# A change to a kernel

A Trainium2 kernel in raw Bass. Each change is traced through the code before it is run; then its result is given, and at the end why.

## The inputs

From the reference program:

~~~python
kernel_name = 'mk_macaron_d1_jaxref_r8_1f7a91'
~~~

The reference program's inputs, by name, type and shape:

~~~text
L0_attn_x: float32 [1, 2048, 128]
L0_attn_in_proj_w: float32 [128, 288]
L0_attn_conv_w: float32 [4, 1, 288]
L0_attn_conv_b: float32 [288]
L0_attn_theta: float32 [1, 1, 32, 4, 4]
L0_attn_decay_slopes: float32 [28]
L0_attn_anchor_slopes: float32 [4]
L0_attn_score_scale: float32 [32]
L0_attn_deriv_logits: float32 [3]
L0_attn_norm_scale: float32 [32]
L0_attn_W_re: float32 [16, 4]
L0_attn_W_im: float32 [16, 4]
L0_attn_out_proj_w: float32 [128, 128]
L0_ffn_gate_w: float32 [8, 128]
L0_ffn_gate_b: float32 [8]
L0_ffn_w1: float32 [8, 512, 128]
L0_ffn_b1: float32 [8, 512]
L0_ffn_w2: float32 [8, 128, 512]
L0_ffn_b2: float32 [8, 128]
~~~

## The kernel

This version passes the check below. Parts that the changes do not touch are left out, as marked.

~~~python
from contextlib import ExitStack
import numpy as np
import concourse.bass as bass
from concourse import mybir
F32 = mybir.dt.float32
BF16 = mybir.dt.bfloat16
I32 = mybir.dt.int32
ALU = mybir.AluOpType
ACT = mybir.ActivationFunctionType
AX = mybir.AxisListType
P = 128
L = 2048
D = 128
NT = L // P
GT = 4
NG = NT // GT
CH = GT * P
E = 8
HID = 512
HC = HID // P
NBLK = NT + E - 1
RING = 4
LEAD = 3
TURNS = (NBLK - LEAD - RING) // RING
K = 32
H = D // K
M = 4
A = 4
CK = 4
PAD = CK - 1
TOTAL = 2 * D + K
EPS = 1e-5
ROUND = 12582912.0
# ... lines 34 to 36 left out
S_DIV = 1.0 / (2.0 * H * M)
class Steps:
    def __init__(self, engine, semaphore):
        self.engine, self.semaphore, self.count = engine, semaphore, 0
    def did(self, instruction):
        self.count += 1
        instruction.then_inc(self.semaphore, 1)
    def wait(self):
        self.engine.wait_ge(self.semaphore, self.count)
    def then(self, instruction):
        self.did(instruction)
        self.wait()
def build(nc, x, gate_w, gate_b, w1, b1, w2, b2, in_w, conv_w, conv_b, theta, score_par, deriv,
          norm_scale, w_reim, out_w, out):
    with ExitStack() as ctx:
        def sb(name, shape, dt=F32):
            return ctx.enter_context(nc.sbuf_tensor(name, shape, dt))
        def pb(name, shape=(P, 512), dt=F32):
            return ctx.enter_context(nc.psum_tensor(name, list(shape), dt))
        def sem(name):
            return ctx.enter_context(nc.semaphore(name))
        sorted_rows = nc.dram_tensor("sorted_rows", (NBLK * P, D), F32, kind="Internal").ap()
        slot_rows = nc.dram_tensor("slot_rows", (NBLK * P, D), F32, kind="Internal").ap()
        sorted_v = sorted_rows.rearrange("(b p) d -> p b d", p=P)
# ... lines 61 to 69 left out
        cbv_sb = sb("cbv_sb", [P, 2])
        th_sb = sb("th_sb", [P, M])
        sp_sb = sb("sp_sb", [P, CK + 3])
        dl_sb = sb("dl_sb", [P, 3])
        dmix = sb("dmix", [P, 8])
        ns_sb = sb("ns_sb", [P, 2, M])
        wri_sb = sb("wri_sb", [P, 2, M, H])
        wbd_sb = sb("wbd_sb", [P, 2 * M, K, H])
        ow_sb = sb("ow_sb", [P, D])
        ident = sb("ident", [P, P])
        head_mask = sb("head_mask", [P, K])
        before = sb("before", [P, P], BF16)
        ones_b = sb("ones_b", [P, P], BF16)
        first_tile = sb("first_tile", [P, E, NT])
        rev_e = sb("rev_e", [P, E])
        ones_e = sb("ones_e", [P, E])
# ... lines 86 to 91 stand in the diff
        anchor = sb("anchor", [P, 4])
        head_i = sb("head_i", [P, 1], I32)
        xr = sb("xr", [P, NT, D])
        xn = sb("xn", [P, NT, D])
        yg = sb("yg", [P, NT, D])
        rows = sb("rows", [P, RING, D])
        res = sb("res", [P, NBLK, D])
        st = sb("st", [P, NT, 6])
        ln = sb("ln", [P, 8, NT])
# ... lines 101 to 106 left out
        cmp_b = sb("cmp_b", [1, NBLK, E])
        exp_f = sb("exp_f", [1, NBLK])
        exp_i = sb("exp_i", [1, NBLK], I32)
        xT = sb("xT", [P, PAD + L])
        xsT = sb("xsT", [P, 2, P])
        hb = sb("hb", [P, 2, HID])
        hT = sb("hT", [P, 2, HID])
        zs = sb("zs", [P, PAD + CH])
# ... lines 115 to 132 stand in the diff
        p_a = pb("p_a")
        p_b = pb("p_b")
        p_c = pb("p_c")
        p_d = pb("p_d")
        p_y = pb("p_y")
# ... lines 138 to 143 stand in the diff
        SQS = p_m[:, 3 * P:4 * P]
        s_x = [sem(f"s_x{g}") for g in range(NG)]
        s_small = sem("s_small")
# ... lines 147 to 149 left out
        s_zero = sem("s_zero")
# ... lines 151 to 158 left out
        th_ready = sem("th_ready")
        pre_dve = sem("pre_dve")
        pre_act = sem("pre_act")
        xn_ready = sem("xn_ready")
        xt_done = sem("xt_done")
        xT_ready = sem("xT_ready")
# ... lines 165 to 170 left out
        xsT_ready = sem("xsT_ready")
        h_done = sem("h_done")
        hb_ready = sem("hb_ready")
        th_done = sem("th_done")
        hT_ready = sem("hT_ready")
        y_done = sem("y_done")
# ... lines 177 to 182 stand in the diff
        pw_ready = sem("pw_ready")
        zv_done = sem("zv_done")
        zg_done = sem("zg_done")
        pwp_done = sem("pwp_done")
# ... lines 187 to 193 stand in the diff
        cos_ready = sem("cos_ready")
        g_ready = sem("g_ready")
        im_ready = sem("im_ready")
        re_ready = sem("re_ready")
        re_sums = sem("re_sums")
        im_sums = sem("im_sums")
        dmx_ready = sem("dmx_ready")
        sq_ready = sem("sq_ready")
        w_done = sem("w_done")
        sq_done = sem("sq_done")
        rs_ready = sem("rs_ready")
        rsp_done = sem("rsp_done")
        yt_ready = sem("yt_ready")
        o_done = sem("o_done")
# ... lines 208 to 213 left out
        def _(sp):
            x_v = x.rearrange("(n p) d -> p n d", p=P)
            out_v = out.rearrange("(n p) d -> p n d", p=P)
            for g in range(NG):
                sp.dma_start(xr[:, GT * g:GT * (g + 1), :], x_v[:, GT * g:GT * (g + 1), :]).then_inc(s_x[g], 16)
            for dst, src in ((gw_sb[:, :], gate_w), (gb_sb[:, :], gate_b.broadcast_to([P, E])),
                             (inw_sb[:, :], in_w),
                             (cw_sb[:, :, :].rearrange("p a b -> p (a b)"), conv_w.broadcast_to([P, CK * 2 * D])),
                             (cbv_sb[:, 0:1], conv_b[:, 0:D].rearrange("a p -> p a")),
                             (cbv_sb[:, 1:2], conv_b[:, D:2 * D].rearrange("a p -> p a")),
                             (th_sb[:, :], theta), (sp_sb[:, :], score_par),
                             (dl_sb[:, :], deriv.broadcast_to([P, 3])),
                             (ns_sb[:, :, :], norm_scale), (wri_sb[:, :, :, :], w_reim),
# ... lines 227 to 233 stand in the diff
            sp.dma_start(b2_sb[:, :, :].rearrange("p e d -> p (e d)"), b2.broadcast_to([P, E * D])).then_inc(s_b, 16)
            def blocks(f):
                b0 = NBLK * f
                def load(b, r):
                    sp.dma_start(rows[:, r % RING, :], sorted_v[:, bass.ds(b, 1), :].rearrange("p a d -> p (a d)")).then_inc(s_rows[r % RING], 16)
                def store(b):
                    sp.wait_ge(yb_ready, b + b0 + 1)
                    sp.dma_start(slot_v[:, bass.ds(b, 1), :], res[:, bass.ds(b, 1), :]).then_inc(s_store, 16)
                def turn(b, r):
                    sp.wait_ge(tx_done, b + b0 - RING + 1)
                    load(b, r)
                    if r > RING:
                        store(b - RING - 1)
                sp.wait_ge(s_scat, 16 * NT * (f + 1))
# ... lines 248 to 254 left out
                for b in range(NBLK - RING - 1, NBLK):
# ... lines 256 to 258 left out
            for g in range(NG):
                sp.wait_ge(x_ready, 2 * NG + g + 1)
                sp.dma_start(out_v[:, GT * g:GT * (g + 1), :], xr[:, GT * g:GT * (g + 1), :]).then_inc(s_out, 16)
            sp.wait_ge(s_out, 16 * NG)
        @block.gpsimd
        def _(pool):
            steps = Steps(pool, pool_step)
            g_ = nc.gpsimd
# ... lines 267 to 272 stand in the diff
            steps.did(g_.memset(first_tile[:, :, :], 1.0))
            steps.did(g_.memset(ones_e[:, :], 1.0))
            steps.did(g_.memset(carry[:, :, :], 0.0))
            steps.did(g_.memset(xT[:, 0:PAD], 0.0))
            steps.did(g_.iota(rev_e[:, :], pattern=[[-1, E]], base=E, channel_multiplier=0, allow_small_or_imprecise_dtypes=True))
            steps.did(g_.iota(blk_no[:, :], pattern=[[1, NBLK]], base=0, channel_multiplier=0, allow_small_or_imprecise_dtypes=True))
            steps.did(g_.iota(head_i[:, :], pattern=[[0, 1]], base=0, channel_multiplier=1))
            steps.did(g_.memset(expand[:, :], 1.0))
            steps.wait()
            steps.did(g_.affine_select(out=ident[:, :], in_=ident[:, :], compare_op=ALU.not_equal, fill=1.0, base=0,
                                       pattern=[[-1, P]], channel_multiplier=1))
            steps.did(g_.affine_select(out=before[:, :], in_=before[:, :], compare_op=ALU.is_ge, fill=0.0, base=-1,
# ... lines 285 to 288 left out
            g_.affine_select(out=head_mask[:, :], in_=head_mask[:, :], compare_op=ALU.is_ge, fill=0.0, base=H - 1,
                             pattern=[[H, K]], channel_multiplier=-1).then_inc(const_ready, 1)
# ... lines 291 to 300 left out
            g_.tensor_scalar(th_sb[:, :], th_sb[:, :], float(1 / (2 * np.pi)), 0.0, ALU.mult, ALU.add).then_inc(th_ready, 1)
# ... lines 302 to 308 left out
            def scatter(f):
                pool.wait_ge(slot_ready, f + 1)
                if f == 0:
                    pool.wait_ge(s_zero, 16)
                for n in range(NT):
                    g_.indirect_dma_start(out=sorted_rows[:, :], out_offset=bass.IndirectOffsetOnAxis(ap=slot_i[:, n:n + 1], axis=0),
                                          in_=xn[:, n, :], in_offset=None).then_inc(s_scat, 16)
            def gather(f):
                pool.wait_ge(s_store, 16 * NBLK * (f + 1))
                if f:
                    pool.wait_ge(x_ready, NG)
                for n in range(NT):
# ... lines 321 to 349 stand in the diff
        def _(act):
            steps = Steps(act, act_step)
            def to_free(q):
                g = q % NG
                act.wait_ge(xt_done, q + 1)
                nc.scalar.copy(xT[:, PAD + CH * g:PAD + CH * (g + 1)], p_t[:, :]).then_inc(xT_ready, 1)
            for g in range(NG):
                to_free(g)
            act.wait_ge(pre_dve, 1)
            nc.scalar.activation(ln1[:, 1:2], ln1[:, 0:1], ACT.Exp, scale=-1.0).then_inc(pre_act, 1)
            act.wait_ge(pre_dve, 2)
            nc.scalar.activation(dl_sb[:, :], dl_sb[:, :], ACT.Exp).then_inc(pre_act, 1)
            act.wait_ge(pre_dve, 3)
            nc.scalar.activation(tw[:, :], pos[:, :], ACT.Exp, scale=ln1[:, 0:1]).then_inc(pre_act, 1)
            def blocks(f):
# ... lines 365 to 376 stand in the diff
                copy_x(1, 1)
                for b in range(LEAD):
                    copy_x(b + 2, b + 2)
# ... lines 380 to 384 left out
                for b in range(NBLK - RING, NBLK):
                    if b + 2 < NBLK:
                        copy_x(b + 2, b + 2)
                    relu(b, b)
# ... lines 389 to 403 stand in the diff
                    act.wait_ge(im_ready, c)
# ... lines 405 to 411 stand in the diff
                    act.wait_ge(sq_done, c)
                act.wait_ge(re_sums, M * (c + 1))
                nc.scalar.activation(sq[:, 0:M, :], num[:, 0:M, :], ACT.Square).then_inc(sq_ready, 1)
                act.wait_ge(dmx_ready, c + 1)
                nc.scalar.activation(sq[:, 2 * M, :], dmx, ACT.Square, scale=float(np.sqrt(EPS / S_DIV / H))).then_inc(sq_ready, 1)
                act.wait_ge(im_sums, M * (c + 1))
                nc.scalar.activation(sq[:, M:2 * M, :], num[:, M:2 * M, :], ACT.Square).then_inc(sq_ready, 1)
            blocks(0)
# ... lines 420 to 456 stand in the diff
                g = q % NG
                pe.wait_ge(xT_ready, q + 1)
                if q >= 2 * NG:
                    pe.wait_ge(slot_ready, 1)
                for n in range(GT * g, GT * (g + 1)):
                    last = mm(LOG[:, n, :], xT[:, PAD + P * n:PAD + P * (n + 1)], gw_sb[:, :], start=True, stop=True)
                last.then_inc(lg_done, 1)
            def ranks(f):
                pe.wait_ge(oh_ready, f + 1)
                oh_v = oh[:, :, :].rearrange("p e n -> p (e n)")
                mm(p_m[:, P:2 * P], before[:, :], oh_v, start=True, stop=True)
                mm(p_m[:, 2 * P:3 * P], ones_b[:, :], oh_v, start=True, stop=True).then_inc(rank_done, 1)
            def blocks(f):
                b0 = NBLK * f
# ... lines 471 to 491 stand in the diff
                def expert_out(b, r, e):
                    pe.wait_ge(hT_ready, b + b0 + 1)
                    if r + b0 >= 2:
                        pe.wait_ge(yb_ready, b + b0 - 1)
                    for j in range(HC):
                        last = mm(p_ys[r % 2][:, 0:P], hT[:, r % 2, P * j:P * (j + 1)],
                                  w2_sb[:, bass.ds(e, 1), j, :].rearrange("p a d -> p (a d)"),
                                  start=(j == 0), stop=(j == HC - 1))
                    last.then_inc(y_done, 1)
# ... lines 501 to 523 left out
                for b in range(NBLK - RING, NBLK):
                    if b + 1 < NBLK:
                        e_h = expert(b + 1)
                    if b + 2 < NBLK:
                        turn_x(b + 2, b + 2)
                    if b + 1 < NBLK:
                        hidden(b + 1, b + 1, e_h)
                    e_y = expert(b - 1)
# ... lines 532 to 539 stand in the diff
            def project_values(c):
                if c >= 1:
                    pe.wait_ge(val_ready, c)
                for j in range(CK):
                    last = mm(p_a[:, :], cw_sb[:, j, 0:D], xT[:, CH * c + j:CH * c + j + CH], start=(j == 0), stop=(j == CK - 1))
                last.then_inc(zv_done, 1)
            def project_gates(c):
                if c >= 1:
                    pe.wait_ge(gate_ready, c)
                for j in range(CK):
                    last = mm(p_b[:, :], cw_sb[:, j, D:2 * D], xT[:, CH * c + j:CH * c + j + CH], start=(j == 0), stop=(j == CK - 1))
                last.then_inc(zg_done, 1)
# ... lines 552 to 595 stand in the diff
                turn(q)
                logits(q)
            ranks(0)
            blocks(0)
            turn(NG)
            turn(NG + 1)
# ... lines 602 to 633 stand in the diff
        def _(dve):
            steps = Steps(dve, dve_step)
            v = nc.vector
            ts, tt, stt = v.tensor_scalar, v.tensor_tensor, v.scalar_tensor_tensor
            def over(ap, n):
                return ap.rearrange("p (a m) -> p a m", a=1).broadcast_to([ap.shape[0], n, ap.shape[1]])
            def each(ap, n):
                return ap.rearrange("p (m a) -> p m a", a=1).broadcast_to([ap.shape[0], ap.shape[1], n])
            def rsqrt(y, a, t):
                steps.then(ts(y.bitcast(I32), a.bitcast(I32), -0.5, RSQRT_SEED, ALU.mult, ALU.add))
                for _ in range(3):
                    steps.then(stt(t, y, -0.5, y, ALU.mult, ALU.mult))
                    steps.then(tt(t, t, a, ALU.mult))
                    steps.then(stt(y, t, 1.5, y, ALU.add, ALU.mult))
            def half_sum(g, f):
# ... lines 649 to 679 stand in the diff
                steps.then(tt(by_token, LOG, over(gb_sb[:, :], NT), ALU.add))
                steps.then(v.tensor_reduce(mx[:, :], by_token, AX.X, ALU.max))
                steps.then(tt(rt[:, 0, :, :], lg[:, :, :], over(mx[:, :], E), ALU.is_equal))
                steps.then(tt(rt[:, 0, :, :], rt[:, 0, :, :], each(rev_e[:, :], NT), ALU.mult))
                steps.then(v.tensor_reduce(mx[:, :], rt[:, 0, :, :].rearrange("p e n -> p n e"), AX.X, ALU.max))
                tt(oh[:, :, :], rt[:, 0, :, :], over(mx[:, :], E), ALU.is_equal).then_inc(oh_ready, 1)
                dve.wait_ge(rank_done, f + 1)
                steps.then(v.tensor_tensor_scan(rt[:, 1, :, :].rearrange("p e n -> p (e n)"),
                                                first_tile[:, :, :].rearrange("p e n -> p (e n)"),
                                                p_m[:, 2 * P:3 * P], 0.0, ALU.mult, ALU.add))
                steps.did(tt(rt[:, 0, :, :], rt[:, 1, :, :], TOT, ALU.subtract))
                steps.then(ts(re8[:, 0, :], rt[:, 1, :, NT - 1], 1.0 / P, 0.5 - 1.0 / (2 * P), ALU.mult, ALU.add))
                steps.did(tt(rt[:, 0, :, :], rt[:, 0, :, :], RANK, ALU.add))
                steps.then(ts(re8[:, 0, :], re8[:, 0, :], ROUND_POS, ROUND_POS, ALU.add, ALU.subtract))
                steps.then(v.tensor_tensor_scan(re8[:, 1, :], ones_e[:, :], re8[:, 0, :], 0.0, ALU.mult, ALU.add))
                steps.did(tt(cmp_b[:, :, :], each(blk_no[:, :], E), over(re8[0:1, 1, :], NBLK), ALU.is_ge))
                steps.then(tt(re8[:, 2, :], re8[:, 1, :], re8[:, 0, :], ALU.subtract))
                steps.then(stt(rt[:, 0, :, :], each(re8[:, 2, :], NT), float(P), rt[:, 0, :, :], ALU.mult, ALU.add))
                steps.then(tt(rt[:, 0, :, :], rt[:, 0, :, :], oh[:, :, :], ALU.mult))
                steps.then(v.tensor_reduce(mx[:, :], rt[:, 0, :, :].rearrange("p e n -> p n e"), AX.X, ALU.add))
                v.tensor_copy(slot_i[:, :], mx[:, :]).then_inc(slot_ready, 1)
                steps.then(v.tensor_reduce(exp_f[:, :], cmp_b[:, :, :], AX.X, ALU.add))
                ts(exp_i[:, :], exp_f[:, :], float(E - 1), None, ALU.min).then_inc(ids_ready, 1)
                dve.wait_ge(ids_ready, f + 1)
            def blocks(f):
                b0 = NBLK * f
# ... lines 706 to 712 stand in the diff
                def add_b2(b, r):
                    e = dve.value_load(exp_i[0:1, bass.ds(b, 1)], min_val=0, max_val=E - 1)
                    dve.wait_ge(y_done, b + b0 + 1)
                    tt(res[:, bass.ds(b, 1), :].rearrange("p a d -> p (a d)"), p_ys[r % 2][:, 0:P],
                       b2_sb[:, bass.ds(e, 1), :].rearrange("p a d -> p (a d)"), ALU.add).then_inc(yb_ready, 1)
                if f == 0:
                    dve.wait_ge(s_b, 32)
                else:
                    dve.wait_ge(s_store, 16 * NBLK)
# ... lines 722 to 735 left out
            def prelude():
# ... lines 737 to 739 left out
                ts(ln1[:, 0:1].bitcast(I32), slope.bitcast(I32), 0x7FFFFFFF, None, ALU.bitwise_and).then_inc(pre_dve, 1)
                steps.then(v.tensor_reduce(dmix[:, 0:1], dl_sb[:, :], AX.X, ALU.max))
                ts(dl_sb[:, :], dl_sb[:, :], dmix[:, 0:1], None, ALU.subtract).then_inc(pre_dve, 1)
# ... lines 743 to 748 left out
                steps.then(ts(ln1[:, 2:3], ln1[:, 1:2], 2.0, None, ALU.add))
                steps.then(v.reciprocal(ln1[:, 2:3], ln1[:, 2:3]))
                steps.then(tt(ln1[:, 1:2], ln1[:, 1:2], ln1[:, 2:3], ALU.mult))
                steps.then(tt(ln1[:, 2:3], ln1[:, 1:2], ln1[:, 1:2], ALU.mult))
                steps.then(ts(ln1[:, 3:4], ln1[:, 2:3], 1.0 / 15, None, ALU.mult))
                for n in range(13, 1, -2):
                    steps.then(stt(ln1[:, 3:4], ln1[:, 3:4], 1.0 / n, ln1[:, 2:3], ALU.add, ALU.mult))
                steps.then(stt(ln1[:, 3:4], ln1[:, 3:4], 1.0, ln1[:, 1:2], ALU.add, ALU.mult))
                steps.then(ts(ln1[:, 4:5], slope, 0.0, None, ALU.max))
                stt(ln1[:, 0:1], ln1[:, 3:4], -2.0, ln1[:, 4:5], ALU.mult, ALU.subtract).then_inc(pre_dve, 1)
                dve.wait_ge(pre_act, 2)
# ... lines 760 to 830 stand in the diff
            blocks(0)
            for g in range(NG):
# ... lines 833 to 855 stand in the diff
                half_sum(g, 1)
def kernel(**inputs):
    import concourse.bacc as _bacc
    from concourse.bass_utils import run_bass_kernel_spmd as _run
    a = {k.removeprefix("L0_"): np.asarray(v) for k, v in inputs.items()}
    wri = np.stack([a["attn_W_re"].reshape(H, M, H), a["attn_W_im"].reshape(H, M, H)], axis=1)
    slopes = np.concatenate([a["attn_decay_slopes"], a["attn_anchor_slopes"]])
    ns = a["attn_norm_scale"].reshape(2, H, M).transpose(1, 0, 2)
    heads = np.concatenate([a["attn_conv_w"].reshape(CK, TOTAL)[:, 2 * D:], a["attn_conv_b"][None, 2 * D:],
                            a["attn_score_scale"][None], slopes[None]]).T
    arrays = {
        "x": a["attn_x"].reshape(L, D),
# ... lines 868 to 891 left out
~~~

## The check

Each version is built for the chip and then run in the instruction-level simulator with its race detector on. The run must end, and the outputs must be finite and agree with the reference within bounds. A version can fail by a data race, a semaphore race, a deadlock, NaN or inf, wrong values, a read of memory that it has not written, or a refusal by the build. The simulator fills memory that was never written with NaN and refuses most reads of bytes that still belong to an earlier tile.

## Change 1, to the kernel above

~~~diff
--- before.py
+++ after.py
@@ -86,6 +86,7 @@
         blk_no = sb("blk_no", [1, NBLK])
         zeros = sb("zeros", [P, D])
         half_pi = sb("half_pi", [P, 1])
+        round_c = sb("round_c", [P, 1])
         expand = sb("expand", [P, P])
         pos = sb("pos", [P, CH])
         tw = sb("tw", [P, CH])
@@ -115,18 +116,19 @@
         sx = sb("sx", [P, CH])
         pw = sb("pw", [P, CH])
         val = sb("val", [P, 2, CH])
-        gate = sb("gate", [P, 3, CH])
+        gate = sb("gate", [P, NG, CH])
         ub = sb("ub", [P, M, CH])
         vb = sb("vb", [P, M, CH])
         sn = res[:, 0:NT, :].rearrange("p n d -> p (n d)").rearrange("p (m t) -> p m t", m=M)
         cs = sb("cs", [P, M, CH])
         ga, g_sb = hb[:, 0, :], hb[:, 1, :]
         dmx, ygt = hT[:, 0, :], hT[:, 1, :]
+        imb = yg[:, :, :].rearrange("p n d -> p (n d)").rearrange("p (m t) -> p m t", m=M)
         num = sb("num", [P, 2 * M + 1, CH])
         carry = sb("carry", [P, 2 * M + 1, 1])
         sq = sb("sq", [P, 2 * M + 1, CH])
-        nw = sb("nw", [P, 4, P])
-        rs = sb("rs", [P, GT, K, H])
+        nw = sb("nw", [P, 3, P + GT])
+        rs = rows[:, :, :].rearrange("p n (k h) -> p n k h", h=H)
         ln1 = sb("ln1", [P, 5])
         p_t = pb("p_t")
         p_m = pb("p_m")
@@ -138,6 +140,7 @@
         p_x = pb("p_x")
         p_h, p_ht = (p_a, p_b), (p_c, p_d)
         p_xs, p_ys = (p_x, p_t), (p_y, p_m)
+        p_hd = (p_y, p_x)
         LOG = p_m[:, 0:P].rearrange("p (n e) -> p n e", e=E)
         RANK = p_m[:, P:2 * P].rearrange("p (e n) -> p e n", e=E)
         TOT = p_m[:, 2 * P:3 * P].rearrange("p (e n) -> p e n", e=E)
@@ -177,6 +180,7 @@
         yb_ready = sem("yb_ready")
         x_ready = sem("x_ready")
         zs_ready = sem("zs_ready")
+        dmix_ready = sem("dmix_ready")
         s_done = sem("s_done")
         sx_ready = sem("sx_ready")
         ex_ready = sem("ex_ready")
@@ -187,7 +191,10 @@
         pwp_used = sem("pwp_used")
         val_ready = sem("val_ready")
         gate_ready = sem("gate_ready")
-        uv_ready = sem("uv_ready")
+        u_ready = sem("u_ready")
+        v_ready = sem("v_ready")
+        poly_ready = sem("poly_ready")
+        sqs_ready = sem("sqs_ready")
         r_ready = sem("r_ready")
         abs_ready = sem("abs_ready")
         sin_ready = sem("sin_ready")
@@ -227,7 +234,7 @@
                              (ow_sb[:, :], out_w)):
                 sp.dma_start(dst, src).then_inc(s_small, 16)
             sp.wait_ge(const_ready, 1)
-            sp.dma_start(sorted_v, zeros[:, :].rearrange("p (a d) -> p a d", a=1).broadcast_to([P, NBLK, D])).then_inc(s_zero, 16)
+            sp.dma_start(sorted_v, zeros[:, 0:D].rearrange("p (a d) -> p a d", a=1).broadcast_to([P, NBLK, D])).then_inc(s_zero, 16)
             sp.dma_start(w1_sb[:, :, :], w1).then_inc(s_w1, 16)
             sp.dma_start(b1_sb[:, :, :].rearrange("p e h -> p (e h)"), b1.broadcast_to([P, E * HID])).then_inc(s_b, 16)
             sp.dma_start(w2_sb[:, :, :, :], w2).then_inc(s_w2, 16)
@@ -267,6 +274,7 @@
             g_.memset(zeros[:, :], 0.0).then_inc(const_ready, 1)
             steps.did(g_.memset(ident[:, :], 0.0))
             steps.did(g_.memset(half_pi[:, :], float(np.pi / 2)))
+            steps.did(g_.memset(round_c[:, :], ROUND))
             steps.did(g_.memset(head_mask[:, :], 1.0))
             steps.did(g_.memset(before[:, :], 1.0))
             steps.did(g_.memset(ones_b[:, :], 1.0))
@@ -321,29 +329,41 @@
                     g_.indirect_dma_start(out=yg[:, n, :], out_offset=None, in_=slot_rows[:, :],
                                           in_offset=bass.IndirectOffsetOnAxis(ap=slot_i[:, n:n + 1], axis=0)).then_inc(s_gat[n // GT], 16)
             def phases(c):
+                x_c = val[:, c % 2, :]
                 pool.wait_ge(val_ready, c + 1)
-                pool.wait_ge(th_ready, 1)
-                if c >= 1:
-                    pool.wait_ge(sin_ready, c)
+                if c >= 1:
                     pool.wait_ge(cos_ready, c)
+                    pool.wait_ge(g_ready, c)
+                else:
+                    pool.wait_ge(dmix_ready, 1)
+                    pool.wait_ge(th_ready, 1)
                 for m in range(M):
-                    g_.tensor_scalar(ub[:, m, :], val[:, c % 2, :], th_sb[:, m:m + 1], 0.0, ALU.mult, ALU.add).then_inc(uv_ready, 1)
-                    g_.tensor_scalar(vb[:, m, :], val[:, c % 2, :], th_sb[:, m:m + 1], ROUND, ALU.mult, ALU.add).then_inc(uv_ready, 1)
+                    g_.tensor_scalar(ub[:, m, :], x_c, th_sb[:, m:m + 1], 0.0, ALU.mult, ALU.add).then_inc(u_ready, 1)
+                steps.then(g_.tensor_scalar(ga, x_c, dmix[:, 6:7], dmix[:, 4:5], ALU.mult, ALU.add))
+                g_.tensor_tensor(ga, ga, x_c, ALU.mult).then_inc(poly_ready, 1)
             def imag(c):
                 pool.wait_ge(g_ready, c + 1)
                 pool.wait_ge(sin_ready, c + 1)
                 if c >= 1:
-                    pool.wait_ge(sq_ready, 3 * c)
-                    pool.wait_ge(w_done, c)
-                g_.tensor_tensor(num[:, M:2 * M, :], sn[:, :, :],
+                    pool.wait_ge(im_sums, M * c)
+                g_.tensor_tensor(imb, sn[:, :, :],
                                  g_sb.rearrange("p (a n) -> p a n", a=1).broadcast_to([P, M, CH]), ALU.mult).then_inc(im_ready, 1)
+            def add_squares(c):
+                pool.wait_ge(sq_ready, 3 * (c + 1))
+                steps.then(g_.tensor_tensor(sq[:, 0:4, :], sq[:, 0:4, :], sq[:, 4:8, :], ALU.add))
+                steps.then(g_.tensor_tensor(sq[:, 0:2, :], sq[:, 0:2, :], sq[:, 2:4, :], ALU.add))
+                g_.tensor_tensor(sq[:, 0, :], sq[:, 0, :], sq[:, 1, :], ALU.add).then_inc(sqs_ready, 1)
             scatter(0)
             gather(0)
             phases(0)
+            imag(0)
+            phases(1)
             for c in range(NG):
-                imag(c)
+                add_squares(c)
                 if c + 1 < NG:
-                    phases(c + 1)
+                    imag(c + 1)
+                if c + 2 < NG:
+                    phases(c + 2)
             scatter(1)
             gather(1)
         @block.scalar
@@ -365,12 +385,12 @@
                 b0 = NBLK * f
                 def copy_x(b, r):
                     act.wait_ge(tx_done, b + b0 + 1)
-                    if r + b0 >= 2:
+                    if isinstance(b, int) and r + b0 >= 2:
                         act.wait_ge(h_done, b + b0 - 1)
                     nc.scalar.copy(xsT[:, r % 2, :], p_xs[r % 2][:, 0:P]).then_inc(xsT_ready, 1)
                 def relu(b, r):
                     act.wait_ge(th_done, b + b0 + 1)
-                    if r + b0 >= 2:
+                    if isinstance(b, int) and r + b0 >= 2:
                         act.wait_ge(y_done, b + b0 - 1)
                     nc.scalar.activation(hT[:, r % 2, :], p_ht[r % 2][:, :], ACT.Relu).then_inc(hT_ready, 1)
                 copy_x(0, 0)
@@ -389,15 +409,23 @@
             def values(c):
                 act.wait_ge(zv_done, c + 1)
                 if c >= 2:
-                    act.wait_ge(uv_ready, 2 * M * (c - 1))
-                    act.wait_ge(dmx_ready, c - 1)
+                    act.wait_ge(poly_ready, c - 1)
                 nc.scalar.activation(val[:, c % 2, :], p_a[:, :], ACT.Identity, bias=cbv_sb[:, 0:1]).then_inc(val_ready, 1)
+            def score_copy(i):
+                h = slice(64 * i, 64 * (i + 1))
+                act.wait_ge(s_done, i + 1)
+                nc.scalar.copy(zs[h, 0:PAD], p_y[h, 0:PAD]).then_inc(zs_ready, 1)
+                nc.scalar.copy(zs[h, PAD:PAD + CH], p_x[h, :]).then_inc(zs_ready, 1)
+            def score_exp(i):
+                h = slice(64 * i, 64 * (i + 1))
+                act.wait_ge(sx_ready, i + 1)
+                nc.scalar.activation(sx[h, :], sx[h, :], ACT.Exp).then_inc(ex_ready, 1)
             def gates(c):
                 act.wait_ge(zg_done, c + 1)
-                if c >= 3:
-                    act.wait_ge(yt_ready, c - 2)
-                nc.scalar.activation(gate[:, c % 3, :], p_b[:, :], ACT.Silu, bias=cbv_sb[:, 1:2]).then_inc(gate_ready, 1)
+                nc.scalar.activation(gate[:, c, :], p_b[:, :], ACT.Silu, bias=cbv_sb[:, 1:2]).then_inc(gate_ready, 1)
             def trig(c):
+                act.wait_ge(u_ready, M * (c + 1))
+                nc.scalar.activation(vb[:, :, :], ub[:, :, :], ACT.Identity, bias=round_c[:, :]).then_inc(v_ready, 1)
                 act.wait_ge(r_ready, c + 1)
                 nc.scalar.activation(ub[:, :, :], vb[:, :, :], ACT.Abs).then_inc(abs_ready, 1)
                 if c >= 1:
@@ -405,7 +433,7 @@
                 nc.scalar.activation(sn[:, :, :], vb[:, :, :], ACT.Sin, scale=-TWO_PI).then_inc(sin_ready, 1)
                 act.wait_ge(abs_ready, c + 1)
                 if c >= 1:
-                    act.wait_ge(re_ready, c)
+                    act.wait_ge(re_sums, M * c)
                 nc.scalar.activation(cs[:, :, :], ub[:, :, :], ACT.Sin, scale=-TWO_PI, bias=half_pi[:, :]).then_inc(cos_ready, 1)
             def squares(c):
                 if c >= 1:
@@ -420,37 +448,36 @@
             to_free(NG)
             to_free(NG + 1)
             values(0)
+            score_copy(0)
+            score_exp(0)
+            gates(0)
+            trig(0)
             to_free(NG + 2)
             values(1)
             to_free(NG + 3)
-            act.wait_ge(s_done, 1)
-            nc.scalar.copy(zs[:, 0:PAD], p_y[:, 0:PAD]).then_inc(zs_ready, 1)
-            nc.scalar.copy(zs[:, PAD:PAD + CH], p_x[:, :]).then_inc(zs_ready, 1)
-            act.wait_ge(sx_ready, 1)
-            nc.scalar.activation(sx[:, :], sx[:, :], ACT.Exp).then_inc(ex_ready, 1)
-            gates(0)
-            trig(0)
+            score_copy(1)
+            score_exp(1)
             gates(1)
-            for c in range(NG):
-                squares(c)
+            for c in range(NG + 2):
+                if c < NG:
+                    squares(c)
                 if c + 1 < NG:
                     trig(c + 1)
-                if c >= 1:
-                    to_free(2 * NG + c - 1)
                 if c + 2 < NG:
                     values(c + 2)
                     gates(c + 2)
-            to_free(3 * NG - 1)
+                if c >= 2:
+                    to_free(2 * NG + c - 2)
             blocks(1)
         @block.tensor
         def _(pe):
             mm = nc.tensor.matmul
             pe.wait_ge(const_ready, 2)
             def turn(q):
-                pe.wait_ge(xn_ready, GT * (q + 1))
                 if q >= 1:
                     pe.wait_ge(xT_ready, q)
                 for n in range(GT):
+                    pe.wait_ge(xn_ready, GT * q + n + 1)
                     last = nc.tensor.transpose(p_t[:, P * n:P * (n + 1)], xn[:, GT * (q % NG) + n, :], ident[:, :])
                 last.then_inc(xt_done, 1)
             def logits(q):
@@ -471,21 +498,15 @@
                 def turn_x(b, r):
                     loads = f * ((NBLK - r % RING + RING - 1) // RING) + r // RING + 1
                     pe.wait_ge(s_rows[r % RING], 16 * loads + (b - r) * (16 // RING))
-                    if r + b0 >= 2:
-                        pe.wait_ge(xsT_ready, b + b0 - 1)
                     nc.tensor.transpose(p_xs[r % 2][:, 0:P], rows[:, r % RING, :], ident[:, :]).then_inc(tx_done, 1)
                 def expert(b):
                     return pe.value_load(exp_i[0:1, bass.ds(b, 1)], min_val=0, max_val=E - 1)
                 def hidden(b, r, e):
                     pe.wait_ge(xsT_ready, b + b0 + 1)
-                    if r + b0 >= 2:
-                        pe.wait_ge(hb_ready, b + b0 - 1)
                     mm(p_h[r % 2][:, :], xsT[:, r % 2, :], w1_sb[:, bass.ds(e, 1), :].rearrange("p a h -> p (a h)"),
                        start=True, stop=True).then_inc(h_done, 1)
                 def turn_h(b, r):
                     pe.wait_ge(hb_ready, b + b0 + 1)
-                    if r + b0 >= 2:
-                        pe.wait_ge(hT_ready, b + b0 - 1)
                     for j in range(HC):
                         last = nc.tensor.transpose(p_ht[r % 2][:, P * j:P * (j + 1)], hb[:, r % 2, P * j:P * (j + 1)], ident[:, :])
                     last.then_inc(th_done, 1)
@@ -532,8 +553,10 @@
                     turn_h(b, b)
                     expert_out(b - 1, b - 1, e_y)
                 expert_out(NBLK - 1, NBLK - 1, expert(NBLK - 1))
-            def scores():
-                for c in range(NG):
+            def scores(i):
+                if i:
+                    pe.wait_ge(zs_ready, 2)
+                for c in range(2 * i, 2 * i + 2):
                     mm(p_x[K * c:K * (c + 1), :], inw_sb[:, 2 * D:TOTAL], xT[:, PAD + CH * c:PAD + CH * (c + 1)], start=True, stop=True)
                     last = mm(p_y[K * c:K * (c + 1), 0:PAD], inw_sb[:, 2 * D:TOTAL], xT[:, CH * c:CH * c + PAD], start=True, stop=True)
                 last.then_inc(s_done, 1)
@@ -552,44 +575,44 @@
             def spread(dst, src):
                 return nc.tensor.transpose(dst, src.rearrange("p k h -> p (k h)"), ident[:, :])
             def weights(c):
-                pe.wait_ge(pw_ready, 1)
+                pe.wait_ge(pw_ready, 1 + c // 2)
                 if c >= 1:
                     pe.wait_ge(pwp_used, c)
                 rows_c = slice(K * c, K * (c + 1))
                 mm(p_c[:, :], expand[rows_c, :], pw[rows_c, :], start=True, stop=True).then_inc(pwp_done, 1)
             def heads(c):
-                if c >= 1:
-                    pe.wait_ge(yt_ready, c)
+                if c >= 2:
+                    pe.wait_ge(yt_ready, c - 1)
+                else:
+                    pe.wait_ge(zs_ready, 4)
                 for i in range(2 * M):
                     if i == 0:
                         pe.wait_ge(re_sums, M * (c + 1))
                     if i == M:
                         pe.wait_ge(im_sums, M * (c + 1))
-                    last = mm(p_y[:, :], wbd_sb[:, i, :, :].rearrange("p k h -> p (k h)"), num[:, i, :],
+                    last = mm(p_hd[c % 2][:, :], wbd_sb[:, i, :, :].rearrange("p k h -> p (k h)"), num[:, i, :],
                               start=(i == 0), stop=(i == 2 * M - 1))
                 last.then_inc(w_done, 1)
             def square_sums(c):
-                pe.wait_ge(sq_ready, 3 * (c + 1))
+                pe.wait_ge(sqs_ready, c + 1)
                 if c >= 1:
                     pe.wait_ge(rs_ready, c)
                 for n in range(GT):
-                    for i in range(2 * M + 1):
+                    for i in (0, 2 * M):
                         last = mm(SQS[:, K * n:K * (n + 1)], sq[:, i, P * n:P * (n + 1)], head_mask[:, :],
                                   start=(i == 0), stop=(i == 2 * M))
                 last.then_inc(sq_done, 1)
             def spread_rs(c):
                 pe.wait_ge(rs_ready, c + 1)
                 if c >= 1:
-                    pe.wait_ge(yt_ready, c)
+                    pe.wait_ge(x_ready, NG + c)
                 for n in range(GT):
                     last = spread(p_d[:, P * n:P * (n + 1)], rs[:, n, :, :])
                 last.then_inc(rsp_done, 1)
             def outputs(c):
                 pe.wait_ge(yt_ready, c + 1)
-                if c >= 1:
-                    pe.wait_ge(x_ready, NG + c)
                 for n in range(GT):
-                    last = mm(p_x[:, P * n:P * (n + 1)], ygt[:, P * n:P * (n + 1)], ow_sb[:, :], start=True, stop=True)
+                    last = mm(p_d[:, P * n:P * (n + 1)], ygt[:, P * n:P * (n + 1)], ow_sb[:, :], start=True, stop=True)
                 last.then_inc(o_done, 1)
             pe.wait_ge(s_small, N_SMALL)
             for q in range(NG):
@@ -602,32 +625,35 @@
             pe.wait_ge(wbd_ready, 2 * M)
             pe.wait_ge(xT_ready, NG + 1)
             project_values(0)
+            pe.wait_ge(xT_ready, NG + 2)
+            scores(0)
+            project_gates(0)
+            weights(0)
             turn(NG + 2)
-            pe.wait_ge(xT_ready, NG + 2)
             project_values(1)
             turn(NG + 3)
             pe.wait_ge(xT_ready, 2 * NG)
-            scores()
-            project_gates(0)
-            weights(0)
+            scores(1)
             project_gates(1)
             weights(1)
-            for c in range(NG):
-                heads(c)
-                square_sums(c)
-                if c >= 1:
-                    turn(2 * NG + c - 1)
+            for c in range(NG + 2):
+                if 1 <= c <= NG:
+                    square_sums(c - 1)
+                if c < NG:
+                    heads(c)
                 if c + 2 < NG:
                     project_values(c + 2)
                     project_gates(c + 2)
-                spread_rs(c)
+                if 1 <= c <= NG:
+                    spread_rs(c - 1)
+                if c >= 2:
+                    turn(2 * NG + c - 2)
+                if 1 <= c <= NG:
+                    outputs(c - 1)
                 if c + 2 < NG:
                     weights(c + 2)
-                if c >= 1:
-                    logits(2 * NG + c - 1)
-                outputs(c)
-            turn(3 * NG - 1)
-            logits(3 * NG - 1)
+                if c >= 2:
+                    logits(2 * NG + c - 2)
             ranks(1)
             blocks(1)
         @block.vector
@@ -649,31 +675,35 @@
                 dve.wait_ge(s_gat[g], 16 * GT * (f + 1))
                 t = slice(GT * g, GT * (g + 1))
                 stt(xr[:, t, :], yg[:, t, :], 0.5, xr[:, t, :], ALU.mult, ALU.add).then_inc(x_ready, 1)
-            def norm(q, n0, nt):
+            def moments(n0, nt, var, loads=False):
                 tiles = slice(0, nt)
                 for n in range(nt):
-                    if q == 0 and n % GT == 0:
+                    if loads and n % GT == 0:
                         dve.wait_ge(s_x[n // GT], 16)
                     steps.did(v.bn_stats(st[:, n, :], xr[:, n0 + n, :]))
                 steps.wait()
                 steps.did(tt(ln[:, 0, tiles], st[:, tiles, 1], st[:, tiles, 4], ALU.subtract))
                 steps.did(tt(ln[:, 1, tiles], st[:, tiles, 1], st[:, tiles, 4], ALU.add))
-                steps.did(tt(ln[:, 2, tiles], st[:, tiles, 2], st[:, tiles, 5], ALU.add))
-                steps.wait()
+                steps.then(tt(ln[:, 2, tiles], st[:, tiles, 2], st[:, tiles, 5], ALU.add))
                 steps.did(stt(ln[:, 3, tiles], ln[:, 0, tiles], 0.25, ln[:, 0, tiles], ALU.mult, ALU.mult))
                 steps.did(ts(ln[:, 4, tiles], ln[:, 1, tiles], 0.5, None, ALU.mult))
-                steps.then(ts(ln[:, 5, tiles], ln[:, 2, tiles], 1.0 / D, EPS, ALU.mult, ALU.add))
-                steps.then(tt(ln[:, 5, tiles], ln[:, 5, tiles], ln[:, 3, tiles], ALU.add))
-                rsqrt(ln[:, 6, tiles], ln[:, 5, tiles], ln[:, 7, tiles])
+                steps.then(ts(ln[:, 2, tiles], ln[:, 2, tiles], 1.0 / D, EPS, ALU.mult, ALU.add))
+                steps.then(tt(var, ln[:, 2, tiles], ln[:, 3, tiles], ALU.add))
+            def normalise(q, n0, nt, rstd):
                 if q == NG:
                     dve.wait_ge(s_scat, 16 * NT)
                     dve.wait_ge(xt_done, NG)
                 if q >= 2 * NG:
                     dve.wait_ge(xt_done, 2 * NG)
                 for n in range(nt):
-                    ts(xn[:, n0 + n, :], xr[:, n0 + n, :], ln[:, 4, n:n + 1], ln[:, 6, n:n + 1],
+                    ts(xn[:, n0 + n, :], xr[:, n0 + n, :], ln[:, 4, n:n + 1], rstd[:, n:n + 1],
                        ALU.subtract, ALU.mult).then_inc(xn_ready, 1)
                 dve.wait_ge(xn_ready, GT * q + nt)
+            def norm(q, n0, nt):
+                tiles = slice(0, nt)
+                moments(n0, nt, ln[:, 5, tiles], loads=(q == 0))
+                rsqrt(ln[:, 6, tiles], ln[:, 5, tiles], ln[:, 7, tiles])
+                normalise(q, n0, nt, ln[:, 6, :])
             def route(f):
                 dve.wait_ge(lg_done, NG * (f + 1))
                 by_token = lg[:, :, :].rearrange("p e n -> p n e")
@@ -706,7 +736,7 @@
                 def add_b1(b, r):
                     e = dve.value_load(exp_i[0:1, bass.ds(b, 1)], min_val=0, max_val=E - 1)
                     dve.wait_ge(h_done, b + b0 + 1)
-                    if r + b0 >= 2:
+                    if isinstance(b, int) and r + b0 >= 2:
                         dve.wait_ge(th_done, b + b0 - 1)
                     tt(hb[:, r % 2, :], p_h[r % 2][:, :], b1_sb[:, bass.ds(e, 1), :].rearrange("p a h -> p (a h)"),
                        ALU.add).then_inc(hb_ready, 1)
@@ -760,71 +790,81 @@
                 steps.then(v.tensor_reduce(dmix[:, 1:2], dl_sb[:, :], AX.X, ALU.add))
                 steps.then(v.reciprocal(dmix[:, 2:3], dmix[:, 1:2]))
                 steps.then(ts(dmix[:, 3:6], dl_sb[:, :], dmix[:, 2:3], None, ALU.mult))
-                steps.then(ts(dmix[:, 6:7], dmix[:, 5:6], -1.0, None, ALU.mult))
-            def score_weights():
-                tap = lambda j: sp_sb[:, j:j + 1]
-                dve.wait_ge(zs_ready, 2)
-                steps.then(ts(sx[:, :], zs[:, PAD:PAD + CH], tap(CK - 1), sp_sb[:, CK:CK + 1], ALU.mult, ALU.add))
+                ts(dmix[:, 6:7], dmix[:, 5:6], -1.0, None, ALU.mult).then_inc(dmix_ready, 1)
+                dve.wait_ge(dmix_ready, 1)
+            def score_weights(i):
+                h = slice(64 * i, 64 * (i + 1))
+                tap = lambda j: sp_sb[h, j:j + 1]
+                dve.wait_ge(zs_ready, 2 * (i + 1))
+                steps.then(ts(sx[h, :], zs[h, PAD:PAD + CH], tap(CK - 1), sp_sb[h, CK:CK + 1], ALU.mult, ALU.add))
                 for j in range(CK - 1):
-                    steps.then(stt(sx[:, :], zs[:, j:j + CH], tap(j), sx[:, :], ALU.mult, ALU.add))
-                steps.then(ts(sx[:, :], sx[:, :], sp_sb[:, CK + 1:CK + 2], -20.0, ALU.mult, ALU.max))
-                ts(sx[:, :], sx[:, :], 20.0, None, ALU.min).then_inc(sx_ready, 1)
-                dve.wait_ge(ex_ready, 1)
+                    steps.then(stt(sx[h, :], zs[h, j:j + CH], tap(j), sx[h, :], ALU.mult, ALU.add))
+                steps.then(ts(sx[h, :], sx[h, :], sp_sb[h, CK + 1:CK + 2], -20.0, ALU.mult, ALU.max))
+                ts(sx[h, :], sx[h, :], 20.0, None, ALU.min).then_inc(sx_ready, 1)
+            def time_weights(i):
+                h = slice(64 * i, 64 * (i + 1))
+                dve.wait_ge(ex_ready, i + 1)
                 dve.wait_ge(pre_act, 3)
-                tt(pw[:, :], sx[:, :], tw[:, :], ALU.mult).then_inc(pw_ready, 1)
+                tt(pw[h, :], sx[h, :], tw[h, :], ALU.mult).then_inc(pw_ready, 1)
             def reduce_phase(c):
-                dve.wait_ge(uv_ready, 2 * M * (c + 1))
+                dve.wait_ge(v_ready, c + 1)
                 stt(vb[:, :, :], vb[:, :, :], ROUND, ub[:, :, :], ALU.subtract, ALU.subtract).then_inc(r_ready, 1)
             def envelope(c):
-                x_c = val[:, c % 2, :]
-                dve.wait_ge(val_ready, c + 1)
-                steps.then(ts(ga, x_c, dmix[:, 6:7], dmix[:, 4:5], ALU.mult, ALU.add))
-                steps.then(tt(ga, ga, x_c, ALU.mult))
+                dve.wait_ge(poly_ready, c + 1)
                 dve.wait_ge(pwp_done, c + 1)
                 if c >= 1:
                     dve.wait_ge(im_ready, c)
-                    dve.wait_ge(re_ready, c)
                 stt(g_sb, ga, dmix[:, 3:4], p_c[:, :], ALU.add, ALU.mult).then_inc(g_ready, 1)
-                v.tensor_tensor_scan(num[:, 2 * M, :], p_c[:, :], ga, carry[:, 2 * M, :], ALU.add, ALU.bypass).then_inc(pwp_used, 1)
+                if c >= 1:
+                    dve.wait_ge(dmx_ready, c)
+                v.tensor_tensor_scan(num[:, 2 * M, :], p_c[:, :], tw[:, :], carry[:, 2 * M, :], ALU.add, ALU.bypass).then_inc(pwp_used, 1)
                 dve.wait_ge(pwp_used, c + 1)
+                steps.then(v.tensor_copy(carry[:, 2 * M, :], num[:, 2 * M, CH - 1:CH]))
                 if c >= 1:
                     dve.wait_ge(sq_ready, 3 * c)
                 ts(dmx, num[:, 2 * M, :], 1e-4, None, ALU.max).then_inc(dmx_ready, 1)
             def running_sums(c):
                 dve.wait_ge(cos_ready, c + 1)
                 dve.wait_ge(g_ready, c + 1)
+                tt(cs[:, :, :], cs[:, :, :], over(g_sb, M), ALU.mult).then_inc(re_ready, 1)
+                dve.wait_ge(re_ready, c + 1)
                 if c >= 1:
                     dve.wait_ge(sq_ready, 3 * c)
                     dve.wait_ge(w_done, c)
-                tt(num[:, 0:M, :], cs[:, :, :], over(g_sb, M), ALU.mult).then_inc(re_ready, 1)
-                dve.wait_ge(re_ready, c + 1)
                 for m in range(M):
-                    v.tensor_tensor_scan(num[:, m, :], num[:, m, :], num[:, m, :], carry[:, m, :], ALU.add, ALU.bypass).then_inc(re_sums, 1)
+                    v.tensor_tensor_scan(num[:, m, :], cs[:, m, :], cs[:, m, :], carry[:, m, :], ALU.add, ALU.bypass).then_inc(re_sums, 1)
                 dve.wait_ge(im_ready, c + 1)
-                for m in range(M, 2 * M):
-                    v.tensor_tensor_scan(num[:, m, :], num[:, m, :], num[:, m, :], carry[:, m, :], ALU.add, ALU.bypass).then_inc(im_sums, 1)
+                for m in range(M):
+                    v.tensor_tensor_scan(num[:, M + m, :], imb[:, m, :], imb[:, m, :], carry[:, M + m, :], ALU.add, ALU.bypass).then_inc(im_sums, 1)
                 dve.wait_ge(re_sums, M * (c + 1))
                 dve.wait_ge(im_sums, M * (c + 1))
-                steps.then(v.tensor_copy(carry[:, :, :], num[:, :, CH - 1:CH]))
-            def scale(c):
-                dve.wait_ge(sq_done, c + 1)
-                steps.then(ts(nw[:, 0, :], SQS, S_DIV, None, ALU.mult))
-                if c >= 1:
-                    dve.wait_ge(rsp_done, c)
-                rsqrt(nw[:, 1, :], nw[:, 0, :], nw[:, 2, :])
-                v.tensor_copy(rs[:, :, :, :].rearrange("p n k h -> p (n k) h"), each(nw[:, 1, :], H)).then_inc(rs_ready, 1)
+                steps.then(v.tensor_copy(carry[:, 0:2 * M, :], num[:, 0:2 * M, CH - 1:CH]))
+            def tail(c_rs, c_ln):
+                if c_ln is not None:
+                    dve.wait_ge(o_done, c_ln + 1)
+                    t = slice(GT * c_ln, GT * (c_ln + 1))
+                    tt(xr[:, t, :], xr[:, t, :], p_d[:, :].rearrange("p (n d) -> p n d", d=D), ALU.add).then_inc(x_ready, 1)
+                    dve.wait_ge(x_ready, NG + c_ln + 1)
+                    moments(GT * c_ln, GT, nw[:, 0, P:P + GT])
+                if c_rs is not None:
+                    dve.wait_ge(sq_done, c_rs + 1)
+                    steps.then(ts(nw[:, 0, 0:P], SQS, S_DIV, None, ALU.mult))
+                used = slice(0 if c_rs is not None else P, P + GT if c_ln is not None else P)
+                rsqrt(nw[:, 1, used], nw[:, 0, used], nw[:, 2, used])
+                if c_rs is not None:
+                    if c_rs >= 1:
+                        dve.wait_ge(rsp_done, c_rs)
+                    v.tensor_copy(rs[:, :, :, :].rearrange("p n k h -> p (n k) h"), each(nw[:, 1, 0:P], H)).then_inc(rs_ready, 1)
+                if c_ln is not None:
+                    normalise(2 * NG + c_ln, GT * c_ln, GT, nw[:, 1, P:P + GT])
             def gated(c):
                 dve.wait_ge(rsp_done, c + 1)
                 dve.wait_ge(gate_ready, c + 1)
                 if c >= 1:
                     dve.wait_ge(o_done, c)
-                steps.then(tt(ygt, gate[:, c % 3, :], p_d[:, :], ALU.mult))
+                steps.then(tt(ygt, gate[:, c, :], p_d[:, :], ALU.mult))
                 dve.wait_ge(w_done, c + 1)
-                tt(ygt, ygt, p_y[:, :], ALU.mult).then_inc(yt_ready, 1)
-            def add_heads(c):
-                dve.wait_ge(o_done, c + 1)
-                t = slice(GT * c, GT * (c + 1))
-                tt(xr[:, t, :], xr[:, t, :], p_x[:, :].rearrange("p (n d) -> p n d", d=D), ALU.add).then_inc(x_ready, 1)
+                tt(ygt, ygt, p_hd[c % 2][:, :], ALU.mult).then_inc(yt_ready, 1)
             norm(0, 0, NT)
             route(0)
             prelude()
@@ -833,23 +873,23 @@
                 half_sum(g, 0)
                 dve.wait_ge(x_ready, g + 1)
                 norm(NG + g, GT * g, GT)
-            score_weights()
-            reduce_phase(0)
-            envelope(0)
-            for c in range(NG):
-                running_sums(c)
+                if g == 1:
+                    score_weights(0)
+                    reduce_phase(0)
+                    time_weights(0)
+                    envelope(0)
+            score_weights(1)
+            time_weights(1)
+            for c in range(NG + 2):
+                if c < NG:
+                    running_sums(c)
                 if c + 1 < NG:
                     reduce_phase(c + 1)
                     envelope(c + 1)
                 if c >= 1:
-                    add_heads(c - 1)
-                    dve.wait_ge(x_ready, NG + c)
-                    norm(2 * NG + c - 1, GT * (c - 1), GT)
-                scale(c)
-                gated(c)
-            add_heads(NG - 1)
-            dve.wait_ge(x_ready, 2 * NG)
-            norm(3 * NG - 1, GT * (NG - 1), GT)
+                    tail(c - 1 if c <= NG else None, c - 2 if c >= 2 else None)
+                if 1 <= c <= NG:
+                    gated(c - 1)
             route(1)
             blocks(1)
             for g in range(NG):
~~~

### Trace

1. The hunks, in order.
- Buffers: `round_c` is added; `gate` goes from 3 to `NG` slots; `imb` becomes a view of `yg`; `nw` is reshaped to [P,3,132]; `rs` becomes a view of `rows`.
- PSUM: `p_hd = (p_y, p_x)`; the outputs move to `p_d`.
- Semaphores: `dmix_ready`, `u_ready`, `v_ready`, `poly_ready` and `sqs_ready` are new; `uv_ready` goes.
- SP: the `zeros` source is sliced `0:D`.
- GpSimd: `round_c` memset; `phases` makes `ub` and the polynomial `ga`; `imag` writes `imb`; `add_squares` is new; the order is phases(0), imag(0), phases(1), then the loop.
- ACT: waits in `copy_x`/`relu` are kept only for static `b`; scores go by halves; `trig` makes `vb`; the loop runs `NG + 2` trips.
- PE: `turn` waits per tile; three waits leave the block code; scores go by halves; heads, square sums, spread and outputs are re-pipelined.
- DVE: `norm` is split into `moments`/`normalise`; scores go by halves; scans read `cs` and `imb`; `tail` replaces `scale` and `add_heads`; score half 0 and `envelope(0)` move to `g == 1` inside the half_sum loop.

2. Shapes. `yg` holds 16*128 = 2048 = 4*512 floats, as `imb` needs. `rows` is [128,4,128], split into 32*4, as `rs` needs. `nw` columns 0:128 plus 128:132 fit 132. `gate` grows by one 2 KiB slot and `imb` and `rs` add no storage, so growth is small.

3. Removed PE waits in `blocks`. Could `turn_x(b+2)` overwrite `p_xs` before `copy_x(b)` has read it? `hidden(b)`, earlier on PE, executed `pe.wait_ge(xsT_ready, b + b0 + 1)`, so that copy is done. `turn_h(b-1)` waited for `hb_ready` b before `hidden(b+1)` reuses `p_h`. `expert_out(b-2)` waited for `hT_ready` b-1 before `turn_h(b)` reuses `p_ht`. All three close.

4. Dropped dynamic waits on ACT and DVE. `copy_x(b+2)` overwrites the `xsT` slot read by `hidden(b)`. It waits for `tx_done` b+3, and that transpose follows `hidden(b)` on PE. The Trainium skill's TensorE page states that matmuls start and complete in program order, so the count implies `hidden(b)` finished. `relu(b)` waits on `turn_h(b)`, which follows `expert_out(b-2)`; `add_b1(b)` waits on `hidden(b)`, which follows `turn_h(b-2)`. These close by the same rule.

5. `rs` on `rows`. The first `rs` write is in `tail(0, None)` on DVE, after `blocks(0)` there waited for every `y_done`, hence after every transpose that read `rows`. The loads of f=1 wait for `s_scat` 512, which needs `slot_ready` 2, issued by DVE after `gated(3)` waited for `rsp_done` 4. Closed.

6. `imb` on `yg`: who else holds `yg`? `gather(0)` fills it by 16 indirect DMAs, counted in `s_gat[0..3]`. `half_sum(g, 0)` reads `yg[:, t, :]` with t = 0:4, 4:8, 8:12, 12:16:
`stt(xr[:, t, :], yg[:, t, :], 0.5, xr[:, t, :], ...).then_inc(x_ready, 1)`.
`imag(0)` writes all of it: `g_.tensor_tensor(imb, sn[:, :, :], ...)`. Is `imag(0)` held until `half_sum(3, 0)` has read tiles 12 to 15?

7. Pool's waits between `gather(0)` and that write:
- phases(0): `val_ready` 1, `dmix_ready` 1, `th_ready` 1, and its own step wait.
- imag(0): `g_ready` 1 and `sin_ready` 1; the `im_sums` wait is only for c >= 1.
There is no wait for `x_ready` and none for `s_gat`. `gather` waits for `x_ready` only `if f:`, so not at f=0.

8. Could one of those counts imply the last half_sum? `g_ready` 1 comes from `envelope(0)`, which now sits at `if g == 1:`, after `half_sum(1, 0)` and before `half_sum(2, 0)`. It covers g = 0 and 1 only.
`sin_ready` 1 comes from `trig(0)` on ACT, whose predecessors are to_free(4), to_free(5), values(0), score_copy(0), score_exp(0) and gates(0). These need `xt_done` 6, `zv_done` 1, `s_done` 1, `sx_ready` 1 and `zg_done` 1; `trig(0)` itself needs `u_ready` 4 and `r_ready` 1.
On PE, project_values(0), scores(0) and project_gates(0) all precede turn(6), the first turn to need the tiles normalised at g = 2. On DVE, `sx_ready` 1 and `r_ready` 1 are also inside g == 1. `val_ready` 1 needs only project_values(0), and `dmix_ready` is from `prelude`. Nothing reaches g = 2 or g = 3.

9. Does timing separate them anyway? After `r_ready` 1, ACT runs Abs and Sin over 2048 elements each, near 2 microseconds apiece at the 0.83 ns per element that the Trainium skill's ScalarE page gives. DVE meanwhile runs time_weights(0), envelope(0), half_sum(2), the roughly thirty chained instructions of norm(6), and only then half_sum(3). So `imag(0)` can plausibly be writing before half_sum(3) has read, and no semaphore forbids it.
The gather DMAs of groups 2 and 3 are unordered with that write as well, since `s_gat[2]` and `s_gat[3]` are waited for only by DVE after g == 1. Engines synchronise only through semaphores, so this is a real hazard on `yg[:, 8:16, :]`: a write against a read and a write against a DMA write.

10. The other aliases. `sn` on `res`: `trig(0)` follows `xt_done` 5, which needs half_sum(0) and so a gather issued after all stores. `ga`/`g_sb` on `hb`: the block readers finished before DVE left `blocks(0)`. `imb` at c = 1 waits for `im_sums` 4, so the scans have read it.

11. PSUM. scores(1) writes p_x and p_y after `zs_ready` 2; heads(0) on p_y and heads(1) on p_x come after `zs_ready` 4, which PE waits for in heads(0). `p_d`: `outputs(c)` follows `yt_ready` c+1, so `gated(c)` has read it, and `spread_rs(c)` waits for `x_ready` NG+c, so the outputs were read. `square_sums(c)` waits for `rs_ready` c. These close.

12. Deadlock. At trip c=2, DVE `tail(1, 0)` needs `o_done` 1 from outputs(0), at PE trip 1, and `sq_done` 2 from square_sums(1), which opens PE trip 2. `rsp_done` 1 is from PE trip 1. turn(8) then needs `xn_ready` 36 from that tail, and spread_rs(1) before it needs `rs_ready` 2, issued before normalise. Pool's add_squares(1) needs `sq_ready` 6 from squares(1), fed by the scans of running_sums(1). At c=5 `tail(None, 3)` needs `o_done` 4 from PE trip 4. No cycle appears.

13. The one fault is `imag(0)` writing `yg` while half_sum(2) and half_sum(3) have still to read it. Missing order holds on every schedule; wrong values could also follow, but the race detector meets the unordered accesses first. The forecast is a data race on `yg`.

Verdict before the run: it fails with a data race (chance of passing: 5 in 100).

### Result

The version failed with a data race.

~~~text
RaceCondition: Single-core race (core 0)
WRITE(yg) without proper synchronization with prior op WRITE(yg) that updates s_gat2 to 16, but this WRITE only waited on s_gat2 >= 0. The prior op is SDMA packets on SWDGE queue 0 (qPoolDynamic) engines 0,1,2,3,4,5,6,7,8,9,10,11,12,13,14,15 (#24 on engine 0).
Prior Instruction I-480 :  PL DMACopy out=[dt.float32@yg_set+1024:[[2048, 128], [1, 128]]] in=[dt.float32@slot_rows_set:[[128, 2944], [1, 128]], dt.int32@slot_i_set+8:[[16, 128], [1, 1]], R[Pool_last_index_478]] queue=qPoolDynamic mode=Copy oob_is_err=True cce_op=AluOpType.bypass single_packet=False ant_dge_precooked=False  update:S[s_gat2]+=16
Current Instruction I-514 :  PL TensorTensor wait:S[sin_ready]>=1 out=[dt.float32@yg_set:[[2048, 128], [1, 2048]]] in=[dt.float32@res_set:[[2944, 128], [1, 2048]], dt.float32@hb_set+512:[[1024, 128], [0, 4], [1, 512]]] op=AluOpType.mult  update:S[im_ready]++1
~~~

## Trying a fix

Step 8 of the trace found this. Prior I-480 is the `gather(0)` DMA into `yg+1024`, tile 8, counted by `s_gat2`; current I-514 is `imag(0)` writing `imb` after `sin_ready` 1. That write needs `x_ready` 4, which also covers `half_sum(2, 0)` and `half_sum(3, 0)`.

~~~diff
--- before.py
+++ after.py
@@ -347,4 +347,6 @@
                 if c >= 1:
                     pool.wait_ge(im_sums, M * c)
+                else:
+                    pool.wait_ge(x_ready, NG)
                 g_.tensor_tensor(imb, sn[:, :, :],
                                  g_sb.rearrange("p (a n) -> p a n", a=1).broadcast_to([P, M, CH]), ALU.mult).then_inc(im_ready, 1)
~~~

Each `half_sum` waits for its `s_gat` count and raises `x_ready` after reading its tiles, so count 4 orders all gather writes and reads before `imb`. DVE reaches `half_sum(3, 0)` needing only `phases(0)` from Pool, which precedes the new wait, so no cycle forms. The fifth increment follows `im_ready` 1, hence the wait. A second fault hidden behind this race, in another alias or PSUM reuse, is the main risk. Chance of passing: 83 in 100.

The patched version passed the check.

The run confirms that the added wait removes the race and lets the program finish with right values; the patched version was not run on a chip. The patch cures the fault: `imb` spans all of `yg`, so no smaller count would do. It gives up any overlap of `imag(0)` with `half_sum(2, 0)` and `half_sum(3, 0)`, and of `phases(1)` with `half_sum(3, 0)`. The forecast's "needing only `phases(0)` from Pool" is false: `scatter(0)` and `gather(0)` are needed too, and also precede the wait.

## Why change 1 failed

The deciding rule, from the Trainium skill's DMA page, is that only the full completion count shows that a DMA's data has landed; Pool's issue of a gather ahead of its own write orders nothing. Before the change `imag` wrote `num`, which no gather touches, so these lines needed no order against it. A chip is exposed too: a late gather could overwrite products, or `half_sum` could read them. How often was not run.

The trace in hindsight. Steps 7 and 8 decided it: no wait on `s_gat` or `x_ready`, and `g_ready` 1 reaching only g = 0 and 1. Step 9 named the unordered gather DMAs, the pair the message prints.

Three statements need correcting.
- Step 2, "so growth is small": the declared SBUF sizes shrink. The old `rs` gave up 512 floats per partition and `nw` went from 512 to 396, against 512 more for `gate` and 1 for `round_c`, a net fall of 115 floats.
- Step 9, "roughly thirty chained instructions of norm(6)": the code gives 25 (4 `bn_stats`, 7 arithmetic, 10 in `rsqrt`, 4 normalising), and not all are chained.
- Step 13, "The one fault is `imag(0)` writing `yg` while half_sum(2) and half_sum(3) have still to read it": the reported pair is that write against the gather's write. Both come from the same missing wait.

Step 9's overlap in time was an estimate, not run. The patched version's pass, with one more wait, bears out step 12's finding of no deadlock in the simulator.

To carry over. When a change lays a new buffer over one that DMAs fill in groups, check that the first write through the new name is ordered, by its own wait or through others, after the completion and the last reader of every group whose bytes it covers, especially when its producer moves into an early trip of the loop that drains those groups.
